# A change to a kernel

A Trainium2 kernel in raw Bass. Each change is traced through the code before it is run; then its result is given, and at the end why.

## The inputs

The reference program's inputs, by name, type and shape:

~~~text
x: float32 [8, 512, 512]
ctx_1024: float32 [8, 512, 512]
L0_attn_W_attn: float32 [512, 1536]
L0_attn_b_attn: float32 [1536]
L0_attn_W_proj: float32 [512, 512]
L0_attn_b_proj: float32 [512]
L0_attn_q_gamma: float32 [32]
L0_attn_q_beta: float32 [32]
L0_attn_k_gamma: float32 [32]
L0_attn_k_beta: float32 [32]
L0_xattn_Wq: float32 [512, 512]
L0_xattn_bq: float32 [512]
L0_xattn_Wk: float32 [512, 512]
L0_xattn_bk: float32 [512]
L0_xattn_Wv: float32 [512, 512]
L0_xattn_bv: float32 [512]
L0_xattn_Wo: float32 [512, 512]
L0_xattn_bo: float32 [512]
L0_ffn_w_gate: float32 [2048, 512]
L0_ffn_w_up: float32 [2048, 512]
L0_ffn_w_down: float32 [512, 2048]
~~~

## The kernel

This version passes the check below. Parts that the changes do not touch are left out, as marked.

~~~python
from contextlib import ExitStack
import numpy as np
import concourse.bass as bass
from concourse import mybir
F32 = mybir.dt.float32
F32R = mybir.dt.float32r
BF16 = mybir.dt.bfloat16
FP8 = mybir.dt.float8e4
ALU = mybir.AluOpType
ACT = mybir.ActivationFunctionType
AXX = mybir.AxisListType.X
P = 128
NB, S, D = 8, 512, 512
H, HD = 16, 32
F = 2048
NT = S // P
NC = D // P
HG = P // HD
NG = H // HG
NF = F // 512
KF = F // P
ROUNDS = 4
SLOTS = NG * NT
SCALE = float(HD) ** -0.5
EPS = 1e-5
MAGIC = 1.5 * 2.0 ** 23
MASKED = -1e30
RING = 3
REPLACED = -3e38
LAG = 20
FIRST, LAST = -7, SLOTS * (NB - 1) + LAG + 29
CELLS = 2 * HG
NS = NB * SLOTS
NTILES = NB * NT
NGROUPS = NB * NG
SIGNALS = ["shared_full", "shared_read", "score_full", "score_read", "turned_full", "turned_read",
# ... lines 37 to 40 left out
def on(n):
    return 0 <= n < NS
def tile_at(s, first):
    b, t = divmod(s - first, SLOTS)
    return NT * b + t if 0 <= b < NB and t < NT else None
def self_tile(s):
    return tile_at(s, 14)
def x1_tile(s):
    return tile_at(s, 15)
def cross_tile(s):
    return tile_at(s, LAG + 15)
def x2_tile(s):
    return tile_at(s, LAG + 16)
def feeds(s):
    x = {-6: (0, 1, 2), -4: (3,)}
    ctx = {15: (0, 1), 16: (2, 3)}
    out = []
    for src, table in (("x", x), ("ctx", ctx)):
        for at, tiles in table.items():
            b, rest = divmod(s - at, SLOTS)
            if rest == 0 and 0 <= b < NB:
                out += [(src, NT * b + t) for t in tiles]
    return out
def self_group(s):
    g = s // NT + 1
    return g if 0 <= g < NGROUPS else None
def cross_group(s):
    g = (s - LAG) // NT + 1
    return g if 0 <= g < NGROUPS else None
def mlp_step(s):
    b, at = divmod(s - (LAG + 17), SLOTS)
    t, r = divmod(at, 3)
    return (NT * b + t, r) if 0 <= b < NB and t < NT else (None, None)
def mlp_chunk(s, early):
    t, r = mlp_step(s)
    return [(t, 2 * r + (not early))] if t is not None and r < 2 else []
def mlp_down(s):
    t, r = mlp_step(s)
    return [t] if t is not None and r == 2 else []
def cells(s):
    u = [[] for _ in range(CELLS)]
    g, q = self_group(s), s % NT
    if g is not None:
        for at, cell, unit in ((0, 0, ("self_qkv", g, 0)), (0, 3, ("self_qkv", g, 1)), (0, 6, ("self_qkv", g, 2)),
                               (1, 1, ("self_qkv", g, 3)), (3, 2, ("self_kT", g)), (3, 3, ("self_qT", g))):
            if at == q:
                u[cell].append(unit)
    g = cross_group(s)
    if g is not None:
        for at, cell, unit in ((1, 5, ("cross_v", g)), (2, 0, ("cross_kT", g)), (2, 3, ("cross_qT", g))):
            if at == q:
                u[cell].append(unit)
    if cross_tile(s) is not None:
        u[0].append(("cross_oT", cross_tile(s)))
        u[1].append(("cross_out", cross_tile(s)))
    if x1_tile(s) is not None:
        u[1].append(("feed", "x1", x1_tile(s)))
    if self_tile(s) is not None:
        u[2].append(("self_oT", self_tile(s)))
        u[3].append(("self_out", self_tile(s)))
    if x2_tile(s) is not None:
        u[4].append(("x2T", x2_tile(s)))
    for early, cell in ((True, 2), (False, 6)):
        for t, n in mlp_chunk(s, early):
            u[cell] += [("gate", t, n), ("up", t, n)]
    for t in mlp_down(s):
        for n in range(NF):
            u[3 + n].append(("hT", t, n))
        u[7].append(("down", t))
    for k, f in enumerate(feeds(s)):
        u[5 + k].append(("feed", *f))
    return u
def items(s):
    return [("self" if k % 2 == 0 else "cross", k // 2) for k in range(CELLS)]
def scored(s, which):
    n = s if which == "self" else s - LAG + 1
    return n if on(n) else None
def turned(s, which):
    n = s - 1 if which == "self" else s - LAG - 1
    return n if on(n) else None
ACT_READS = {"cross_oT": 1, "self_oT": 1, "hT": 1, "x2T": 1, "gate": 2, "up": 1, "self_qkv": 2, "cross_v": 1,
             "self_kT": 2, "cross_kT": 2, "self_qT": 2, "cross_qT": 2, "feed": 1}
STACKED = {"self_kT": 0, "self_qT": 1, "cross_kT": 0, "cross_qT": 1}
LOW_PARTS = ((1, 3), (2, 3))
def search(half, steps):
    return [(r, kind, j) for r, kind in steps for j in (2 * half, 2 * half + 1)]
FIRST_MAX = ((0, "max"),)
ROUND_1 = ((0, "replace"), (1, "max"))
ROUND_2 = ((1, "replace"), (2, "max"))
ROUND_3 = ((2, "replace"), (3, "max"), (3, "replace"))
class Counts:
# ... lines 132 to 134 left out
        self.bank, self.before = {}, {}
# ... lines 136 to 166 left out
    def _add(self, name, label):
        self.order.setdefault(name, {})[label] = len(self.order.get(name, {})) + 1
    def two_before(self, name, label):
        return max(0, self.order[name][label] - 2)
    def parity(self, name, label):
        return self.order[name][label] % 2
    def plan(self, name, label):
        self._add(name, label)
    def upto(self, name, label, each=1):
        return each * self.order.get(name, {}).get(label, 0)
    def step(self, name, label, each=1):
        self.given[name] = self.given.get(name, 0) + 1
        assert self.order[name][label] == self.given[name], (name, label)
        return each
    def end(self):
        for name, labels in self.order.items():
            assert self.given.get(name, 0) == len(labels), (name, self.given.get(name, 0), len(labels))
def decoder_layer(nc, x, ctx_in, W_attn, b_attn, W_proj, b_proj, q_gamma, q_beta, k_gamma, k_beta,
                  Wq, bq, Wk, bk, Wv, bv, Wo, bo, w_gate, w_up, w_down, out):
    x_rows = x.rearrange("b s d -> (b s) d")
    ctx_rows = ctx_in.rearrange("b s d -> (b s) d")
    out_rows = out.rearrange("b s d -> (b s) d")
    wa_dram = nc.dram_tensor("wa_by_group", (NG, P, NC, 3, P), F32, kind="Internal").ap()
    wc_dram = nc.dram_tensor("wc_by_group", (NG, P, NC, 3, P), F32, kind="Internal").ap()
    x1_rows = nc.dram_tensor("x1_rows", (NB * S, D), F32, kind="Internal").ap()
    x2_rows = nc.dram_tensor("x2_rows", (NB * S, D), F32, kind="Internal").ap()
    with ExitStack() as keep:
        def sb(name, shape, dt=F32, stack=keep):
            return stack.enter_context(nc.sbuf_tensor(name, shape, dt))
        def sem(name, stack=keep):
            return stack.enter_context(nc.semaphore(name))
        banks = [keep.enter_context(nc.psum_tensor(f"bank{k}", [P, 512], F32)) for k in range(8)]
# ... lines 199 to 227 left out
        part = [sb(f"part{k}", [P, 2, S], F32R) for k in range(2)]
# ... lines 229 to 232 left out
        PT = [sb(f"PT{k}", [P, S]) for k in range(2)]
# ... lines 234 to 245 left out
        xres, rown = sb("xres", [P, D]), sb("rown", [P, D])
        x1res = sb("x1res", [P, D])
# ... lines 248 to 253 left out
        x2t = sb("x2t", [P, D])
        hh = sb("hh", [P, NF, 512])
        hmx, hcol = sb("hmx", [P, NF]), sb("hcol", [P, 4])
        hT = sb("hT", [P, KF, P], BF16)
        x2res = sb("x2res", [P, D])
# ... lines 259 to 265 left out
            def _(dve):
                for v in (*sv, *cv):
                    dve.memset(v[:, :, :, HD:HD + 1], 1.0)
        def pipeline():
            C = Counts()
# ... lines 271 to 275 left out
            slots = range(FIRST, LAST + 1)
            def rows(ap, t):
                return ap[t * P:(t + 1) * P, :]
            fs = [f for s in slots for f in feeds(s)]
# ... lines 280 to 317 left out
            for s in slots:
# ... lines 319 to 327 left out
                        C.plan("dve_rows", (k, t))
                    for k in range(3):
                        C.plan("pool_rows", ("quant", t, k))
                t = cross_tile(s)
                if t is not None:
                    for k in ("x2", "stats", "aggr"):
                        C.plan("dve_rows", (k, t))
                    for k in range(6):
                        C.plan("pool_rows", ("ln", t, k))
                for t in mlp_down(s - 1):
                    C.plan("h_dve", ("out", t))
                for early, at in ((False, s - 1), (True, s)):
                    for t, n in mlp_chunk(at, early):
                        C.plan("h_pool", ("t1", t, n))
                        C.plan("h_pool", ("r", t, n))
                        C.plan("h_pool", ("h", t, n))
                        C.plan("h_dve", ("max", t, n))
                        if n == NF - 1:
                            for k in ("amax", "clip", "inv"):
                                C.plan("h_dve", (k, t))
                            C.plan("h_pool", ("scale", t))
                            for q in range(NF):
                                C.plan("h_pool", ("q", t, q))
            def freed(eng, u):
                b = C.before[u]
                if b is None:
                    return
                if b[0] in ACT_READS:
                    eng.wait_ge(shared_read, upto("shared_read", (b, ACT_READS[b[0]] - 1)))
                elif b[0] == "cross_out":
                    eng.wait_ge(dve_rows, upto("dve_rows", ("x2", b[1])))
                elif b[0] == "self_out":
                    eng.wait_ge(x1_stats, upto("x1_stats", ("x1", b[1])))
                else:
                    eng.wait_ge(h_dve, upto("h_dve", ("out", b[1])))
            def copied(eng, u, heads=range(HG)):
                k = STACKED[u[0]]
                for j in heads:
                    eng.wait_ge(part_out[k][j], upto(f"part_out{k}_{j}", (u, 3), 16))
            def ssq_group(u):
                return u[1] if u[0] == "self_qT" else min(NGROUPS - 1, u[1] + LAG // NT)
            def four(ap):
                return ap.rearrange("p (c n) -> p c n", c=4)
            with nc.Block() as block:
                @block.sync
                def _(sp):
                    def load_weights(which, g, before):
                        if before:
                            sp.wait_ge(shared_full, upto("shared_full", before))
                        sp.dma_start(w_group[:].rearrange("p c (k n) -> p c k n", k=3),
                                     (wa_dram if which == "self" else wc_dram)[g % NG]).then_inc(
                                         w_in, step("w_in", (which, g), 16))
                    def load_feed(f):
                        src, t = f
                        n = ring[f]
                        if n >= RING:
                            sp.wait_ge(shared_full, upto("shared_full", ("feed", *fs[n - RING])))
                        sp.dma_start(feed[n % RING][:], rows(x_rows if src == "x" else ctx_rows, t)).then_inc(
                            feed_in[n % RING], step(f"feed_in{n % RING}", f, 16))
                    def store_y(t):
                        sp.wait_ge(h_dve, upto("h_dve", ("out", t)))
                        sp.dma_start(rows(out_rows, t), x2res[:]).then_inc(y_out, step("y_out", t, 16))
                    def copy_part(u, j):
                        k, stack = STACKED[u[0]], stack_of[u[0]]
                        which = u[0].split("_")[0]
                        sp.wait_ge(score_full, upto("score_full", (which, NT * u[1] - 1, j)))
                        sp.wait_ge(shared_read, upto("shared_read", (u, 0)))
                        sp.wait_ge(part_low, upto("part_low", u))
                        for r in range(4):
                            sp.dma_start(stack[r * HD:(r + 1) * HD, j, :].bitcast(F32),
                                         part[k][j * HD:(j + 1) * HD, int(r in LOW_PARTS[k]), :].bitcast(F32)).then_inc(
                                             part_out[k][j], step(f"part_out{k}_{j}", (u, r), 16))
                    pending = list(fs)
                    done = 0
                    for s in slots:
                        done += len(feeds(s - 1))
                        while pending and ring[pending[0]] - RING < done:
                            load_feed(pending.pop(0))
                        t = x1_tile(s)
                        if t is not None:
                            sp.wait_ge(x1_stats, upto("x1_stats", ("x1", t)))
                            sp.dma_start(rows(x1_rows, t), xres[:]).then_inc(x1_out, step("x1_out", t, 16))
                        t = x2_tile(s)
                        if t is not None:
                            sp.wait_ge(dve_rows, upto("dve_rows", ("x2", t)))
                            sp.dma_start(rows(x2_rows, t), x2t[:]).then_inc(x2_out, step("x2_out", t, 16))
                        t = cross_tile(s)
                        if t is not None:
                            if t:
                                sp.wait_ge(dve_rows, upto("dve_rows", ("x2", t - 1)))
                            sp.wait_ge(x1_out, upto("x1_out", t, 16))
                            sp.dma_start(x1res[:], rows(x1_rows, t)).then_inc(x1res_in, step("x1res_in", t, 16))
                        t = self_tile(s)
                        if t is not None:
                            if t:
                                sp.wait_ge(x1_out, upto("x1_out", t - 1, 16))
                                sp.wait_ge(x1_norm, upto("x1_norm", (t - 1, 4)))
                            sp.dma_start(xres[:], rows(x_rows, t)).then_inc(xres_in, step("xres_in", t, 16))
                        for t in mlp_down(s):
                            sp.wait_ge(x2_out, upto("x2_out", t, 16))
                            if t:
                                sp.wait_ge(y_out, upto("y_out", t - 1, 16))
                            sp.dma_start(x2res[:], rows(x2_rows, t)).then_inc(x2res_in, step("x2res_in", t, 16))
                        for at, which, g, before in loads:
                            if at == s:
                                load_weights(which, g, before)
                        mine = [u for cell in cells(s) for u in cell if u[0] in STACKED]
                        if mine:
                            k_unit, q_unit = mine
                            for unit, j in ((k_unit, 0), (k_unit, 1), (q_unit, 0), (q_unit, 1),
                                            (k_unit, 2), (q_unit, 2), (k_unit, 3), (q_unit, 3)):
                                copy_part(unit, j)
                        for t in mlp_down(s - 1):
                            store_y(t)
                    sp.wait_ge(x1_out, 16 * NTILES)
                    sp.wait_ge(x2_out, 16 * NTILES)
                    sp.wait_ge(y_out, 16 * NTILES)
                @block.tensor
                def _(pe):
                    def free(name, read, label):
                        if C.two_before(name, label):
                            pe.wait_ge(read, C.two_before(name, label))
                    def out_of(which, m):
                        at = 0 if which == "self" else 256
                        return out_ps[m % 2][:, at:at + HG * (HD + 1)]
                    def bank_free(s):
                        if on(s - 3):
                            pe.wait_ge(so_norm, upto("so_norm", s - 3))
                        if on(s - LAG - 3):
                            pe.wait_ge(co_norm, upto("co_norm", s - LAG - 3))
                    def probs(s, which, j):
                        m = turned(s, which)
# ... lines 460 to 488 left out
                    def scores(s, which, j):
# ... lines 490 to 497 left out
                        if which == "self":
                            pe.matmul(ps[:, 0:(qt + 1) * P], sq_stack[:, j, qt * P:(qt + 1) * P], sk_stack[:, j, 0:(qt + 1) * P],
                                      start=True, stop=False)
                            pe.matmul(ps[:, qt * P:(qt + 1) * P], ident16[:], mask16[:], start=False,
                                      stop=True).then_inc(score_full, step("score_full", label))
                        else:
                            pe.matmul(ps[:], cq_stack[:, j, qt * P:(qt + 1) * P], ck_stack[:, j, :], start=True,
                                      stop=True).then_inc(score_full, step("score_full", label))
                    def turn(ps, src):
                        for c in range(4):
                            mm = pe.transpose(ps[:, c * P:(c + 1) * P], src(c), ident[:])
                        return mm
                    def unit(u, s):
                        ps = shared_ps[C.bank[u]]
                        freed(pe, u)
                        kind = u[0]
                        if kind == "cross_oT":
                            pe.wait_ge(co_norm, upto("co_norm", SLOTS * (u[1] // NT) + SLOTS - NT + u[1] % NT))
                            mm = turn(ps, lambda c: co[:, u[1] % NT, c * P:(c + 1) * P])
                        elif kind == "self_oT":
                            pe.wait_ge(so_norm, upto("so_norm", SLOTS * (u[1] // NT) + SLOTS - NT + u[1] % NT))
                            mm = turn(ps, lambda c: so[:, u[1] % NT, c * P:(c + 1) * P])
                        elif kind in ("cross_out", "self_out"):
# ... lines 521 to 537 left out
                        elif kind == "down":
                            pe.wait_ge(shared_read, upto("shared_read", (("hT", u[1], NF - 1), 0)))
                            for c in range(KF):
                                mm = pe.matmul(ps[:], hT[:, c, :], wdT[:, c, :], start=c == 0, stop=c == KF - 1)
# ... lines 542 to 606 left out
                        def read(k, *a, **kw):
                            return act.activation(*a, **kw).then_inc(shared_read, step("shared_read", (u, k)))
# ... lines 609 to 657 left out
                    def copy_turned(s, which, j):
                        m = turned(s, which)
                        label = (which, m, j)
                        k, n = C.parity("turned_full", label), (m % NT + 1) * P if which == "self" else S
                        act.wait_ge(turned_full, upto("turned_full", label))
                        act.activation(PT[k][:, 0:n], turned_ps[k][:, 0:n], ACT.Copy).then_inc(
                            turned_read, step("turned_read", label))
                    def copy_scores(s, which, j):
                        m = scored(s, which)
                        label = (which, m, j)
                        k, n = C.parity("score_full", label), (m % NT + 1) * P if which == "self" else S
                        dst = sP[j // 2][:, j % 2, 0:n] if which == "self" else cS[m % 2][j][:]
                        act.wait_ge(score_full, upto("score_full", label))
                        act.activation(dst, score_ps[k][:, 0:n], ACT.Copy).then_inc(score_read, step("score_read", label))
                    def self_exp(m, j):
                        if on(m):
                            p = sP[j // 2][:, j % 2, 0:(m % NT + 1) * P]
                            act.wait_ge(sbias, upto("sbias", (m, j // 2)))
                            act.activation(p, p, ACT.Exp, bias=snb[:, j:j + 1], scale=SCALE).then_inc(sexp, step("sexp", (m, j)))
                    def cross_exp(c, j):
                        if on(c):
                            act.wait_ge(cbias, upto("cbias", (c, j // 2)))
                            act.wait_ge(topk, upto("topk", (c, 0, "replace", j)))
                            act.activation(cS[c % 2][j][:], cS[c % 2][j][:], ACT.Exp, bias=cnb[c % 2][:, j:j + 1],
                                           scale=SCALE).then_inc(cexp, step("cexp", (c, j)))
                    def rest_exp(c, j):
                        if on(c):
                            act.wait_ge(topk, upto("topk", (c, ROUNDS - 1, "replace", j)))
                            act.activation(cW[j][:], cW[j][:], ACT.Exp, bias=cnb[c % 2][:, j:j + 1],
                                           scale=SCALE).then_inc(crest, step("crest", (c, j)))
# ... lines 688 to 719 left out
                def _(dve):
                    def top(c, half, steps):
                        if not on(c):
                            return
                        for r, kind, j in search(half, steps):
                            src = cS[c % 2][j] if r == 0 else cW[j]
                            if kind == "max":
                                if r == 0:
                                    dve.wait_ge(score_read, upto("score_read", ("cross", c, j)))
                                    dve.wait_ge(cbias, upto("cbias", (c - 1, half)))
                                    dve.wait_ge(topk, upto("topk", (c - 1, ROUNDS - 1, "replace", j)))
                                else:
                                    dve.wait_ge(topk, upto("topk", (c, r - 1, "replace", j)))
                                dve.max(top8[:, j, r, :], src[:]).then_inc(topk, step("topk", (c, r, "max", j)))
                            else:
                                dve.wait_ge(topk, upto("topk", (c, r, "max", j)))
                                if r == 0:
                                    dve.wait_ge(cprob, upto("cprob", (c - 1, j)))
                                dve.match_replace(cW[j][:], top8[:, j, r, :], src[:], REPLACED).then_inc(
                                    topk, step("topk", (c, r, "replace", j)))
                    def norms(s):
# ... lines 741 to 754 left out
                        for k, n, o_t, unit in ((0, m, so, "self_oT"), (1, c, co, "cross_oT")):
# ... lines 756 to 758 left out
                            if b and g == 0:
                                dve.wait_ge(shared_full, upto("shared_full", (unit, NT * (b - 1) + qt)))
                            mult = dve.tensor_tensor(o_t[:, qt, g * P:(g + 1) * P].rearrange("p (h d) -> p h d", h=HG),
                                                     o[:, k, :, 0:HD], rr[:, k, :].unsqueeze(2).to_broadcast([P, HG, HD]),
# ... lines 763 to 767 left out
                    def cross_rows(s):
# ... lines 769 to 771 left out
                        dve.wait_ge(shared_full, upto("shared_full", ("cross_out", t)))
                        dve.wait_ge(x1res_in, upto("x1res_in", t, 16))
                        if t:
                            dve.wait_ge(x2_out, upto("x2_out", t - 1, 16))
                            dve.wait_ge(pool_rows, upto("pool_rows", ("ln", t - 1, 5)))
                        dve.tensor_tensor(x2t[:], shared_ps[C.bank[("cross_out", t)]][:], x1res[:], ALU.add).then_inc(
                            dve_rows, step("dve_rows", ("x2", t)))
                        dve.wait_ge(dve_rows, upto("dve_rows", ("x2", t)))
                        dve.bn_stats(mstat[:], x2t[:]).then_inc(dve_rows, step("dve_rows", ("stats", t)))
                        dve.wait_ge(dve_rows, upto("dve_rows", ("stats", t)))
                        dve.bn_aggr(mv[:], mstat[:]).then_inc(dve_rows, step("dve_rows", ("aggr", t)))
                    def self_rows(s):
                        t = self_tile(s)
                        if t is None:
                            return
                        dve.wait_ge(shared_full, upto("shared_full", ("self_out", t)))
                        dve.wait_ge(xres_in, upto("xres_in", t, 16))
                        dve.tensor_tensor(xres[:], shared_ps[C.bank[("self_out", t)]][:], xres[:], ALU.add).then_inc(
                            x1_stats, step("x1_stats", ("x1", t)))
                        dve.wait_ge(x1_stats, upto("x1_stats", ("x1", t)))
                        dve.bn_stats(x1stat[:], xres[:]).then_inc(x1_stats, step("x1_stats", ("stats", t)))
                        dve.wait_ge(x1_stats, upto("x1_stats", ("stats", t)))
                        if t:
                            dve.wait_ge(x1_norm, upto("x1_norm", (t - 1, 4)))
                        dve.bn_aggr(x1mv[:], x1stat[:]).then_inc(x1_stats, step("x1_stats", ("aggr", t)))
                    def row_scale(s):
                        t = x2_tile(s)
# ... lines 799 to 802 left out
                        if t:
                            dve.wait_ge(pool_rows, upto("pool_rows", ("quant", t - 1, 2)))
                        dve.tensor_reduce(a, rown[:], AXX, ALU.max, apply_absolute_value=True).then_inc(
                            dve_rows, step("dve_rows", ("amax", t)))
                        dve.wait_ge(dve_rows, upto("dve_rows", ("amax", t)))
                        dve.tensor_scalar(a, a, 1e-5, 1.0 / 127.0, ALU.max, ALU.mult).then_inc(
                            dve_rows, step("dve_rows", ("clip", t)))
                        dve.wait_ge(dve_rows, upto("dve_rows", ("clip", t)))
                        dve.reciprocal(mcol[:, 7:8], a).then_inc(dve_rows, step("dve_rows", ("inv", t)))
                    def mlp(s, early):
                        for t, n in mlp_chunk(s, early):
                            dve.wait_ge(h_pool, upto("h_pool", ("h", t, n)))
                            dve.tensor_reduce(hmx[:, n:n + 1], hh[:, n, :], AXX, ALU.max, apply_absolute_value=True).then_inc(
                                h_dve, step("h_dve", ("max", t, n)))
                            if n == NF - 1:
                                dve.wait_ge(h_dve, upto("h_dve", ("max", t, n)))
                                if t:
                                    dve.wait_ge(h_pool, upto("h_pool", ("q", t - 1, NF - 1)))
                                dve.tensor_reduce(hcol[:, 0:1], hmx[:], AXX, ALU.max).then_inc(h_dve, step("h_dve", ("amax", t)))
                                dve.wait_ge(h_dve, upto("h_dve", ("amax", t)))
                                dve.tensor_scalar(hcol[:, 1:2], hcol[:, 0:1], 1e-5, 1.0 / 127.0, ALU.max, ALU.mult).then_inc(
                                    h_dve, step("h_dve", ("clip", t)))
                                dve.wait_ge(h_dve, upto("h_dve", ("clip", t)))
                                dve.reciprocal(hcol[:, 2:3], hcol[:, 1:2]).then_inc(h_dve, step("h_dve", ("inv", t)))
                    def down(s):
                        for t in mlp_down(s):
                            dve.wait_ge(shared_full, upto("shared_full", ("down", t)))
                            dve.wait_ge(x2res_in, upto("x2res_in", t, 16))
                            dve.wait_ge(h_pool, upto("h_pool", ("scale", t)))
                            dve.scalar_tensor_tensor(x2res[:], shared_ps[C.bank[("down", t)]][:], hcol[:, 3:4], x2res[:],
                                                     ALU.mult, ALU.add).then_inc(h_dve, step("h_dve", ("out", t)))
                    def feed_stats_of(s):
                        for f in feeds(s):
                            if f[0] == "ctx":
                                continue
                            n, p = ring[f], normed.index(f)
                            dve.wait_ge(feed_in[n % RING], upto(f"feed_in{n % RING}", f, 16))
                            if p:
                                dve.wait_ge(feed_stats, upto("feed_stats", (normed[p - 1], 1)))
                            dve.bn_stats(fstat[:], feed[n % RING][:]).then_inc(feed_stats, step("feed_stats", (f, 0)))
                            dve.wait_ge(feed_stats, upto("feed_stats", (f, 0)))
                            if p >= RING:
                                dve.wait_ge(feed_pool, upto("feed_pool", (normed[p - RING], 4)))
                            dve.bn_aggr(fmv[p % RING][:], fstat[:]).then_inc(feed_stats, step("feed_stats", (f, 1)))
                    def sum_squares(s):
                        g = self_group(s)
                        if s % NT == 2 and g is not None:
                            dve.wait_ge(sq_done, upto("sq_done", g))
                            dve.wait_ge(shat_done, upto("shat_done", g - 1))
                            dve.tensor_reduce(srs[:], ssq.rearrange("p (r d) -> p r d", d=HD), AXX, ALU.add).then_inc(
                                sumsq_done, step("sumsq_done", g))
                    def self_maxima(s, half):
                        if on(s):
                            n = (s % NT + 1) * P
                            dve.wait_ge(score_read, upto("score_read", ("self", s, 2 * half + 1)))
                            dve.wait_ge(sbias, upto("sbias", (s - 1, half)))
                            dve.reduce_max(smx[:, 2 * half:2 * half + 2], sP[half][:, :, 0:n], AXX).then_inc(
                                smax, step("smax", (s, half)))
                    for s in slots:
# ... lines 862 to 866 left out
                        norms(s)
                        mlp(s - 1, False)
                        down(s - 1)
                        top(c, 0, ROUND_2)
                        row_scale(s)
                        cross_rows(s)
                        top(c, 0, ROUND_3)
                        top(c, 1, FIRST_MAX)
                        self_maxima(s, 0)
                        self_rows(s)
                        top(c, 1, ROUND_1)
                        feed_stats_of(s + 1)
                        top(c, 1, ROUND_2)
                        mlp(s, True)
                        top(c, 1, ROUND_3)
                @block.gpsimd
                def _(pool):
                    def layer_norm(dst, src, mvt, col, name, sem_, label, ready):
                        ready()
                        pool.tensor_scalar(col[:, 0:1], mvt[:, 1:2], 1.0, EPS, ALU.mult, ALU.add).then_inc(sem_, step(name, label(0)))
                        pool.wait_ge(sem_, upto(name, label(0)))
                        pool.tensor_tensor(col[:, 1:2], col[:, 0:1], minus_half[:, 0:1], ALU.pow).then_inc(sem_, step(name, label(1)))
                        pool.wait_ge(sem_, upto(name, label(1)))
                        pool.tensor_tensor(col[:, 2:3], mvt[:, 0:1], col[:, 1:2], ALU.mult).then_inc(sem_, step(name, label(2)))
                        pool.wait_ge(sem_, upto(name, label(2)))
                        pool.tensor_scalar(col[:, 3:4], col[:, 2:3], -1.0, 0.0, ALU.mult, ALU.add).then_inc(sem_, step(name, label(3)))
                        pool.wait_ge(sem_, upto(name, label(3)))
                        return pool.tensor_scalar(dst, src, col[:, 1:2], col[:, 3:4], ALU.mult, ALU.add)
                    def rows_ln(s):
# ... lines 896 to 898 left out
                        def ready():
                            pool.wait_ge(dve_rows, upto("dve_rows", ("aggr", t)))
                            if t:
                                pool.wait_ge(shared_full, upto("shared_full", ("x2T", t - 1)))
                                pool.wait_ge(pool_rows, upto("pool_rows", ("quant", t - 1, 2)))
                            if t % NT == 0:
                                pool.wait_ge(shared_full, upto("shared_full", ("feed", "x1", min(NTILES - 1, t + 2 * NT - 1))))
                        layer_norm(rown[:], x2t[:], mv, mcol, "pool_rows", pool_rows, lambda k: ("ln", t, k), ready).then_inc(
                            pool_rows, step("pool_rows", ("ln", t, 4)))
                        pool.wait_ge(pool_rows, upto("pool_rows", ("ln", t, 4)))
                        pool.tensor_scalar(mcol[:, 4:5], wscale[:, 0:1], 0.5, 0.0, ALU.mult, ALU.add).then_inc(
                            pool_rows, step("pool_rows", ("ln", t, 5)))
                    def rows_quant(s):
# ... lines 912 to 914 left out
                        k = t % NT
                        pool.wait_ge(dve_rows, upto("dve_rows", ("inv", t)))
                        pool.wait_ge(pool_rows, upto("pool_rows", ("ln", t, 5)))
                        if t >= NT:
                            pool.wait_ge(shared_read, upto("shared_read", (("gate", t - NT, NF - 1), 1)))
                        pool.tensor_tensor(gate_scale[:, k, 0:1], up_amax[:, k:k + 1], mcol[:, 4:5], ALU.mult).then_inc(
                            pool_rows, step("pool_rows", ("quant", t, 0)))
# ... lines 922 to 926 left out
                    def x1_ln(s):
# ... lines 928 to 930 left out
                        def ready():
                            pool.wait_ge(x1_stats, upto("x1_stats", ("aggr", t)))
                            if t:
                                pool.wait_ge(x1_norm, upto("x1_norm", (t - 1, 4)))
                                pool.wait_ge(shared_full, upto("shared_full", ("feed", "x1", t - 1)))
                            if t % NT == 0 and t >= 2 * NT:
                                pool.wait_ge(shared_full, upto("shared_full", ("x2T", t - NT - 1)))
                        layer_norm(rown[:], xres[:], x1mv, x1col, "x1_norm", x1_norm, lambda k: (t, k), ready).then_inc(
                            x1_norm, step("x1_norm", (t, 4)))
                    def silu(s, early):
                        for t, n in mlp_chunk(s, early):
                            pool.wait_ge(shared_read, upto("shared_read", (("gate", t, n), 1)))
                            pool.tensor_scalar(th[:], th[:], 1.0, 1.0, ALU.add, ALU.mult).then_inc(h_pool, step("h_pool", ("t1", t, n)))
                            pool.wait_ge(h_pool, upto("h_pool", ("t1", t, n)))
                            pool.tensor_tensor(hh[:, n, :], th[:], hh[:, n, :], ALU.mult).then_inc(
                                h_pool, step("h_pool", ("r", t, n)))
                            pool.wait_ge(h_pool, upto("h_pool", ("r", t, n)))
                            pool.wait_ge(shared_read, upto("shared_read", (("up", t, n), 0)))
                            pool.tensor_tensor(hh[:, n, :], hh[:, n, :], uc[:], ALU.mult).then_inc(
                                h_pool, step("h_pool", ("h", t, n)))
                    def inner_quant(s):
                        for t, n in mlp_chunk(s, False):
                            if n == NF - 1:
                                pool.wait_ge(h_dve, upto("h_dve", ("inv", t)))
                                if t:
                                    pool.wait_ge(h_dve, upto("h_dve", ("out", t - 1)))
                                pool.tensor_tensor(hcol[:, 3:4], hcol[:, 1:2], wscale[:, 2:3], ALU.mult).then_inc(
                                    h_pool, step("h_pool", ("scale", t)))
                                for q in range(NF):
                                    pool.tensor_scalar(hh[:, q, :], hh[:, q, :], hcol[:, 2:3], MAGIC, ALU.mult, ALU.add).then_inc(
                                        h_pool, step("h_pool", ("q", t, q)))
                    def squares(s):
                        g = self_group(s)
                        if s % NT == 1 and g is not None:
                            pool.wait_ge(shared_read, upto("shared_read", (("self_qkv", g, NT - 1), 0)))
                            pool.wait_ge(sumsq_done, upto("sumsq_done", g - 1))
                            x_ = sx[:].rearrange("p t k n -> p (t k n)")
                            if g:
                                copied(pool, ("self_qT", g - 1))
                            pool.tensor_tensor(ssq, x_, x_, ALU.mult).then_inc(sq_done, step("sq_done", g))
# ... lines 971 to 984 left out
                    def low_parts(units):
                        for u in units:
                            if u[0] in STACKED:
                                both = part[STACKED[u[0]]]
                                pool.wait_ge(shared_read, upto("shared_read", (u, 1)))
                                pool.tensor_tensor(both[:, 1, :], both[:, 1, :].bitcast(F32), both[:, 0, :].bitcast(F32),
                                                   ALU.subtract).then_inc(part_low, step("part_low", u))
                    def probability(m, j):
                        if on(m):
                            pool.wait_ge(crest, upto("crest", (m, j)))
                            pool.tensor_tensor(cS[m % 2][j][:], cS[m % 2][j][:], cW[j][:], ALU.subtract).then_inc(
                                cprob, step("cprob", (m, j)))
                    def cross_bias(c, half):
                        if on(c):
                            pool.wait_ge(topk, upto("topk", (c, 0, "max", 2 * half + 1)))
                            pool.wait_ge(crest, upto("crest", (c - 2, 2 * half + 1)))
                            pool.tensor_scalar(cnb[c % 2][:, 2 * half:2 * half + 2], top8[:, 2 * half:2 * half + 2, 0, 0],
                                               -SCALE, 0.0, ALU.mult, ALU.add).then_inc(cbias, step("cbias", (c, half)))
                    def self_bias(s, half):
                        if on(s):
                            pool.wait_ge(smax, upto("smax", (s, half)))
                            pool.wait_ge(sexp, upto("sexp", (s - 1, 2 * half + 1)))
                            pool.tensor_scalar(snb[:, 2 * half:2 * half + 2], smx[:, 2 * half:2 * half + 2], -SCALE, 0.0,
                                               ALU.mult, ALU.add).then_inc(sbias, step("sbias", (s, half)))
                    def feed_ln(s):
                        for f in feeds(s):
                            if f[0] == "ctx":
                                continue
                            n, p = ring[f], normed.index(f)
                            def ready():
                                pool.wait_ge(feed_stats, upto("feed_stats", (f, 1)))
                                if p >= RING:
                                    pool.wait_ge(feed_pool, upto("feed_pool", (normed[p - RING], 4)))
                            layer_norm(feed[n % RING][:], feed[n % RING][:], fmv[p % RING], fcol[p % RING], "feed_pool", feed_pool, lambda k: (f, k),
                                       ready).then_inc(feed_pool, step("feed_pool", (f, 4)))
# ... lines 1020 to 1042 left out
def setup(nc, T):
# ... lines 1044 to 1047 left out
    with ExitStack() as tmp:
        def sb(name, shape, dt=F32):
            return tmp.enter_context(nc.sbuf_tensor(name, shape, dt))
        def sem(name):
            return tmp.enter_context(nc.semaphore(name))
# ... lines 1053 to 1062 left out
        NBIAS = 4 + 3 * NG
# ... lines 1064 to 1098 left out
            def _(pool):
                pool.memset(ident[:], 0.0).then_inc(s_const, 1)
                pool.memset(mask16[:], 0.0).then_inc(s_const, 1)
                pool.memset(ones16[:], 1.0)
                pool.memset(minus_half[:], -0.5)
                pool.wait_ge(s_const, 2)
                pool.affine_select(out=ident[:], in_=ident[:], compare_op=ALU.not_equal, fill=1.0, base=0,
                                   pattern=[[-1, P]], channel_multiplier=1).then_inc(s_const, 1)
                pool.affine_select(out=mask16[:], in_=mask16[:], compare_op=ALU.is_ge, fill=MASKED, base=0,
                                   pattern=[[-1, P]], channel_multiplier=1).then_inc(s_const, 1)
                pool.wait_ge(s_const, 3)
                pool.tensor_copy(ident16[:], ident[:])
# ... lines 1111 to 1141 left out
            def _(pe):
                pe.wait_ge(s_const, 3)
                for k in range(4):
                    pe.wait_ge(s_x[k % 2], 16 * (k // 2 + 1))
                    for o in range(NC):
                        n = k * NC + o
                        if n >= 2:
                            pe.wait_ge(s_xa, n - 1)
                        for c in range(NC):
                            mm = pe.transpose(banks[n % 2][:, c * P:(c + 1) * P], wx[k % 2][:, o, c * P:(c + 1) * P], ident[:])
                        mm.then_inc(s_xp, 1)
# ... lines 1153 to 1166 left out
    with ExitStack() as tmp:
        def sem(name):
            return tmp.enter_context(nc.semaphore(name))
        natural = [tmp.enter_context(nc.sbuf_tensor(f"wnat{k}", [P, 16, 512], F32)) for k in range(3)]
        scratch = tmp.enter_context(nc.sbuf_tensor("scratch", [P, F], BF16))
        ones32 = tmp.enter_context(nc.sbuf_tensor("ones32b", [P, P], F32))
        sums = tmp.enter_context(nc.sbuf_tensor("sums", [P, 3, 4], F32))
        sum3 = tmp.enter_context(nc.sbuf_tensor("sum3", [P, 3], F32))
        winv = tmp.enter_context(nc.sbuf_tensor("winv", [P, 3], F32))
# ... lines 1176 to 1180 left out
            def _(sp):
                for k, w in enumerate((T["w_gate"], T["w_up"])):
                    sp.dma_start(natural[k][:], w.rearrange("(o p) n -> p o n", p=P)).then_inc(s_in[k], 16)
                sp.dma_start(natural[2][:].rearrange("p (a q) n -> p a (q n)", a=4),
                             T["w_down"].rearrange("(a p) n -> p a n", p=P)).then_inc(s_in[2], 16)
            @block.gpsimd
            def _(pool):
                pool.memset(ones32[:], 1.0).then_inc(s_one, 1)
            @block.scalar
            def _(act):
                def absolute(k):
                    act.wait_ge(s_in[k], 16)
                    for q in range(4):
                        n = 4 * k + q
                        if n:
                            act.wait_ge(s_abs, n)
                        act.activation(scratch[:].rearrange("p (a n) -> p a n", a=4), natural[k][:, 4 * q:4 * q + 4, :],
                                       ACT.Abs, accum_out=sums[:, k, q:q + 1]).then_inc(s_abs, 1)
# ... lines 1199 to 1242 left out
NAMES = ["x", "ctx_1024", "L0_attn_W_attn", "L0_attn_b_attn", "L0_attn_W_proj", "L0_attn_b_proj",
# ... lines 1244 to 1246 left out
def kernel(**inputs):
# ... lines 1248 to 1251 left out
    for name in NAMES:
        a = np.ascontiguousarray(inputs[name])
        arrays[f"in_{name}"] = a
        args.append(nc.dram_tensor(f"in_{name}", a.shape, mybir.dt.from_np(a.dtype), kind="ExternalInput").ap())
    out = nc.dram_tensor("out_y", (NB, S, D), F32, kind="ExternalOutput").ap()
# ... lines 1257 to 1260 left out
~~~

## The check

Each version is built for the chip and then run in the instruction-level simulator with its race detector on. The run must end, and the outputs must be finite and agree with the reference within bounds. A version can fail by a data race, a semaphore race, a deadlock, NaN or inf, wrong values, a read of memory that it has not written, or a refusal by the build. The simulator fills memory that was never written with NaN and refuses most reads of bytes that still belong to an earlier tile.

## Change 1, to the kernel above

~~~diff
--- before.py
+++ after.py
@@ -47,10 +47,29 @@
     return tile_at(s, 14)
 def x1_tile(s):
     return tile_at(s, 15)
+def schedule(b):
+    def dense(first):
+        chunks = [(first + 3 * t + r, early) for t in range(NT) for r in range(2) for early in (True, False)]
+        ends = tuple(first + 3 * t + 2 for t in range(NT))
+        return chunks, ends, ends
+    if b == NB - 1:
+        return ((15, 16, 17, 18), *dense(17))
+    if b == NB - 2:
+        return ((15, 17, 18, 19), *dense(20))
+    chunks = [(20, True), (20, False), (21, True), (21, False), (22, False), (23, True), (24, True), (24, False),
+              (25, False), (26, True), (27, True), (29, True), (31, True), (32, True), (32, False), (33, True)]
+    return (15, 17, 18, 19), chunks, (22, 25, 30, 35), (23, 25, 30, 37)
+def planned(s, part, entry, tiles=NT):
+    out = []
+    for b in range(NB):
+        for i, at in enumerate(schedule(b)[part]):
+            if at == entry(s - LAG - SLOTS * b):
+                out.append(tiles * b + i)
+    return out
 def cross_tile(s):
-    return tile_at(s, LAG + 15)
+    return next(iter(planned(s, 0, lambda at: at)), None)
 def x2_tile(s):
-    return tile_at(s, LAG + 16)
+    return cross_tile(s - 1)
 def feeds(s):
     x = {-6: (0, 1, 2), -4: (3,)}
     ctx = {15: (0, 1), 16: (2, 3)}
@@ -67,22 +86,22 @@
 def cross_group(s):
     g = (s - LAG) // NT + 1
     return g if 0 <= g < NGROUPS else None
-def mlp_step(s):
-    b, at = divmod(s - (LAG + 17), SLOTS)
-    t, r = divmod(at, 3)
-    return (NT * b + t, r) if 0 <= b < NB and t < NT else (None, None)
 def mlp_chunk(s, early):
-    t, r = mlp_step(s)
-    return [(t, 2 * r + (not early))] if t is not None and r < 2 else []
+    return [divmod(i, NF) for i in planned(s, 1, lambda at: (at, early), NT * NF)]
+def mlp_inner(s):
+    return planned(s, 2, lambda at: at)
 def mlp_down(s):
-    t, r = mlp_step(s)
-    return [t] if t is not None and r == 2 else []
+    return planned(s, 3, lambda at: at)
 def cells(s):
     u = [[] for _ in range(CELLS)]
-    g, q = self_group(s), s % NT
+    q = s % NT
+    g = s // NT + 2
+    if q == 3 and 0 <= g < NGROUPS:
+        u[5].append(("self_qkv", g, 0))
+    g = self_group(s)
     if g is not None:
-        for at, cell, unit in ((0, 0, ("self_qkv", g, 0)), (0, 3, ("self_qkv", g, 1)), (0, 6, ("self_qkv", g, 2)),
-                               (1, 1, ("self_qkv", g, 3)), (3, 2, ("self_kT", g)), (3, 3, ("self_qT", g))):
+        for at, cell, unit in ((0, 2, ("self_qkv", g, 1)), (0, 5, ("self_qkv", g, 2)),
+                               (1, 3, ("self_qkv", g, 3)), (3, 2, ("self_kT", g)), (3, 3, ("self_qT", g))):
             if at == q:
                 u[cell].append(unit)
     g = cross_group(s)
@@ -97,15 +116,16 @@
         u[1].append(("feed", "x1", x1_tile(s)))
     if self_tile(s) is not None:
         u[2].append(("self_oT", self_tile(s)))
-        u[3].append(("self_out", self_tile(s)))
+        u[4 if q == 2 else 3].append(("self_out", self_tile(s)))
     if x2_tile(s) is not None:
         u[4].append(("x2T", x2_tile(s)))
+    for t in mlp_inner(s):
+        for n in range(NF):
+            u[3 + n].append(("hT", t, n))
     for early, cell in ((True, 2), (False, 6)):
         for t, n in mlp_chunk(s, early):
             u[cell] += [("gate", t, n), ("up", t, n)]
     for t in mlp_down(s):
-        for n in range(NF):
-            u[3 + n].append(("hT", t, n))
         u[7].append(("down", t))
     for k, f in enumerate(feeds(s)):
         u[5 + k].append(("feed", *f))
@@ -334,9 +354,9 @@
                         C.plan("dve_rows", (k, t))
                     for k in range(6):
                         C.plan("pool_rows", ("ln", t, k))
-                for t in mlp_down(s - 1):
-                    C.plan("h_dve", ("out", t))
                 for early, at in ((False, s - 1), (True, s)):
+                    for t in mlp_down(s - 1) if early else ():
+                        C.plan("h_dve", ("out", t))
                     for t, n in mlp_chunk(at, early):
                         C.plan("h_pool", ("t1", t, n))
                         C.plan("h_pool", ("r", t, n))
@@ -403,31 +423,6 @@
                         done += len(feeds(s - 1))
                         while pending and ring[pending[0]] - RING < done:
                             load_feed(pending.pop(0))
-                        t = x1_tile(s)
-                        if t is not None:
-                            sp.wait_ge(x1_stats, upto("x1_stats", ("x1", t)))
-                            sp.dma_start(rows(x1_rows, t), xres[:]).then_inc(x1_out, step("x1_out", t, 16))
-                        t = x2_tile(s)
-                        if t is not None:
-                            sp.wait_ge(dve_rows, upto("dve_rows", ("x2", t)))
-                            sp.dma_start(rows(x2_rows, t), x2t[:]).then_inc(x2_out, step("x2_out", t, 16))
-                        t = cross_tile(s)
-                        if t is not None:
-                            if t:
-                                sp.wait_ge(dve_rows, upto("dve_rows", ("x2", t - 1)))
-                            sp.wait_ge(x1_out, upto("x1_out", t, 16))
-                            sp.dma_start(x1res[:], rows(x1_rows, t)).then_inc(x1res_in, step("x1res_in", t, 16))
-                        t = self_tile(s)
-                        if t is not None:
-                            if t:
-                                sp.wait_ge(x1_out, upto("x1_out", t - 1, 16))
-                                sp.wait_ge(x1_norm, upto("x1_norm", (t - 1, 4)))
-                            sp.dma_start(xres[:], rows(x_rows, t)).then_inc(xres_in, step("xres_in", t, 16))
-                        for t in mlp_down(s):
-                            sp.wait_ge(x2_out, upto("x2_out", t, 16))
-                            if t:
-                                sp.wait_ge(y_out, upto("y_out", t - 1, 16))
-                            sp.dma_start(x2res[:], rows(x2_rows, t)).then_inc(x2res_in, step("x2res_in", t, 16))
                         for at, which, g, before in loads:
                             if at == s:
                                 load_weights(which, g, before)
@@ -437,8 +432,33 @@
                             for unit, j in ((k_unit, 0), (k_unit, 1), (q_unit, 0), (q_unit, 1),
                                             (k_unit, 2), (q_unit, 2), (k_unit, 3), (q_unit, 3)):
                                 copy_part(unit, j)
+                        t = cross_tile(s)
+                        if t is not None:
+                            sp.wait_ge(dve_rows, upto("dve_rows", ("x2", t)))
+                            sp.dma_start(rows(x2_rows, t), x2t[:]).then_inc(x2_out, step("x2_out", t, 16))
+                        t = cross_tile(s + 1)
+                        if t is not None:
+                            if t:
+                                sp.wait_ge(dve_rows, upto("dve_rows", ("x2", t - 1)))
+                            sp.wait_ge(x1_out, upto("x1_out", t, 16))
+                            sp.dma_start(x1res[:], rows(x1_rows, t)).then_inc(x1res_in, step("x1res_in", t, 16))
+                        t = self_tile(s)
+                        if t is not None:
+                            sp.wait_ge(x1_stats, upto("x1_stats", ("x1", t)))
+                            sp.dma_start(rows(x1_rows, t), xres[:]).then_inc(x1_out, step("x1_out", t, 16))
                         for t in mlp_down(s - 1):
                             store_y(t)
+                        for t in mlp_down(s + 1):
+                            sp.wait_ge(x2_out, upto("x2_out", t, 16))
+                            if t:
+                                sp.wait_ge(y_out, upto("y_out", t - 1, 16))
+                            sp.dma_start(x2res[:], rows(x2_rows, t)).then_inc(x2res_in, step("x2res_in", t, 16))
+                        t = self_tile(s + 1)
+                        if t is not None:
+                            if t:
+                                sp.wait_ge(x1_out, upto("x1_out", t - 1, 16))
+                                sp.wait_ge(x1_norm, upto("x1_norm", (t - 1, 4)))
+                            sp.dma_start(xres[:], rows(x_rows, t)).then_inc(xres_in, step("xres_in", t, 16))
                     sp.wait_ge(x1_out, 16 * NTILES)
                     sp.wait_ge(x2_out, 16 * NTILES)
                     sp.wait_ge(y_out, 16 * NTILES)
@@ -873,8 +893,8 @@
                         top(c, 0, ROUND_3)
                         top(c, 1, FIRST_MAX)
                         self_maxima(s, 0)
+                        top(c, 1, ROUND_1)
                         self_rows(s)
-                        top(c, 1, ROUND_1)
                         feed_stats_of(s + 1)
                         top(c, 1, ROUND_2)
                         mlp(s, True)
@@ -949,7 +969,7 @@
                             pool.tensor_tensor(hh[:, n, :], hh[:, n, :], uc[:], ALU.mult).then_inc(
                                 h_pool, step("h_pool", ("h", t, n)))
                     def inner_quant(s):
-                        for t, n in mlp_chunk(s, False):
+                        for t, n in mlp_chunk(s, True) + mlp_chunk(s, False):
                             if n == NF - 1:
                                 pool.wait_ge(h_dve, upto("h_dve", ("inv", t)))
                                 if t:
~~~

### Trace

1. The diff, in order.
- `schedule(b)` and `planned` are new and drive `cross_tile`, `x2_tile`, `mlp_chunk`, `mlp_down` and the new `mlp_inner`.
- `cells`: `self_qkv(g,0)` moves to cell 5 of the slot before. `self_qkv` 1, 2 and 3 move cells. `self_out` takes cell 4 when q==2. `hT` follows `mlp_inner` and precedes `gate`.
- Plan: `("out", t)` of `h_dve` sits between the False and the True chunks.
- SP: the stores of `xres` and `x2t` and the loads of `xres`, `x1res` and `x2res` move to the slot's end, with loads one slot ahead.
- DVE: `top(c, 1, ROUND_1)` goes before `self_rows`.
- Pool: `inner_quant` also takes True chunks.

2. Schedule by hand, b=0, slots relative to LAG=20. Sixteen chunks give divmod(i,4).
- t0 uses 20T, 20F, 21T, 21F, with inner 22 and down 23.
- t1 uses 22F, 23T, 24T, 24F, with inner 25 and down 25.
- t2 uses 25F, 26T, 27T, 29T, with inner 30 and down 30.
- t3 uses 31T, 32T, 32F, 33T, with inner 35 and down 37.
- b=1 starts its chunks at 36T; its n=3 is at 37F and its inner at 38.
- b=6 has dense(20): downs 22, 25, 28, 31. b=7 starts at 17+16=33 on that scale.
- b=7 ends with down at 28, absolute 112+20+28=160. LAST=112+20+29=161, so `mlp_down(s - 1)` at 161 still stores it. No slot gives one tile function two tiles, so `next(iter(...))` drops none.

3. Can `gate` of the next tile overwrite `hh` before `hT` reads it? At 22, `hT` n=0..3 sit in cells 3..6 and `gate` t1 is in cell 6. The reordered loop appends `hT` first, so PE transposes before the new gate. At 25 it is the same. At 35 and 36 a slot separates them. The ACT wait for the `hh` write is left out, but the order that it needs is kept.

4. Can `hT` be overwritten before a delayed `down`? Down t0 is at 23 and the next `hT` at 25; down t3 is at 37 cell 7 and the next `hT` at 38 cell 3. All are later in PE order.

5. Does the `h_dve` order match the plan? In DVE slot 38, `mlp(s - 1, False)` issues max, amax, clip and inv of t4, then `down(s - 1)` issues out t3. The plan visits False chunks, then out, then True chunks. At slot 26, max(t2,0) comes before out t1 in both. The `step` assertions hold.

6. Can scale t4 destroy `hcol[:,3:4]` before down t3 reads it? `inner_quant` waits `h_dve` for `("out", t - 1)`, which is out t3. Out t3 waits only `shared_full` of down t3, `x2res_in` and scale t3, so no circle arises. Clip t4 is preceded by the wait on `("q", t - 1, NF - 1)`, which follows scale t3.

7. True chunks in `inner_quant`: n=3 comes at 29T and 33T for b up to 5. The plan puts scale and the four q right behind h. Neither slot has a second chunk, so calling `inner_quant(s)` after both silus gives that order. The Pool loop itself is left out.

8. SP transfers. `x2res`: loads at 22, 24, 29, 36 and stores at 24, 26, 31, 38. In slot 24, `store_y(t0)` precedes the load of t1, which waits `y_out` of t0. In slot 38, store t3 precedes the load for down 39.
- `xres`: the store waits `("x1", t)`; the next load waits `x1_out` t-1 and `x1_norm` (t-1,4), so its readers are done.
- `x1res`: the load waits x2 of t-1.
- `x2t`: DVE waits `x2_out` t-1 before the next write.
- Each of these semaphores has one transfer in flight, so the full increment of 16 is what is waited for, as the Trainium skill's DMA page requires.

9. Could SP block its own producers? Each late wait is on work of slot s, while the loads that slot needs were issued at the end of s-1. The first `xres` load is at s=13 for self tile 14. `copy_part` waits the score of cell 6 for self and of cell 7 for cross, and nothing in those cells needs SP's later work. The `xres` load at slot end meets the `x1_norm` wait that used to stand near the next slot's start; the feed loads and the `x2res` load have changed sides, and the feed ring runs ahead: x3 is loaded in slot 11 and its statistics are read late in DVE's slot 11.

10. `self_qkv(g,0)` now runs at slot 4g-5. g=0 gives s=-5, after x tiles 0..2 at -6, so its input exists. In steady slots, kT and qT of g-1 are in cells 2 and 3 and the new unit is in cell 5, so `sx` is written after its transposes if ACT waits for them. That wait is left out. `cross_qT`, the last user of `w_group`, is at q==2 cell 3, before it. The `loads` list is left out. A load no earlier than q==0 would hang SP's copy behind PE, but the printed lines do not show such a load. The number of `sv` buffers is left out too. The previous write, at 4g-4 cell 0, already came before the last probabilities of group g-2, which a two-buffer layout could hardly survive.

11. Do `rown` and the quantizer columns stay ordered? `rows_ln` with t%4==0 waits the x1 feed of t+7, at slot 34 cell 1, before cross slot 35. `x1_ln` waits x2T of t-5, long done. `gate_scale` waits gate(t-NT,3): t3's chunk is at 33 and the next rewrite comes with x2T around 36. Closed by these waits.

12. Does the DVE swap make a circle? `ROUND_1` of half 1 waits `cprob` of (c-1, 2) and (c-1, 3). In slot 15, `self_out` is in cell 3 and cell 5 now holds `self_qkv` and a feed. If two shared banks alternate, that feed waits for `self_rows`, now behind those probabilities. They need `rest_exp` of c-1, whose place in the ACT loop is left out; its top-k inputs were issued a slot earlier on DVE. If ACT runs it before cell 5, the chain moves. The printed lines show no closed circle, but this remains the weakest link.

13. New bank coupling at slot 26: the unit that reuses down's bank waits out t1, which follows max(t2,0). That needs silu of slot 25's gate and up, already issued by PE in cell 6 before `down`. It drains without slot 26's units, as far as the lines show.

14. Weighing. Planning order, buffer reuse, the final slot and the DMA chains all close. The riskiest new access is the ACT write for `self_qkv(g,0)` beside kT/qT of g-1, with PE's cell order 2, 3, 5 closing the part that is printed. What remains is a possible deadlock through left-out lines (loads, exponentials). The forecast is a pass, with a hang as the main alternative.

Verdict before the run: it passes the check (chance of passing: 74 in 100).

### Result

The version deadlocked.

~~~text
DeadlockException: Deadlock detected!
simulate(): machine quiescent with 6 timeline(s) still parked — deadlock:
  Core 0: SP waits for an instruction of its own.
  Core 0: SP is stuck at I-5088 (DMACopy, kernel.py:455): y_out (Sem162) is 368 and must be >= 384. SP I-5146 (DMACopy, kernel.py:409) would add 16, but comes 41 instructions after this wait, on the same engine; 8 more instructions would add to it.
  Core 0: ACT is stuck at I-35734 (Activation, kernel.py:691): score_full (Sem126) is 992 and must be >= 993. PE I-24262 (Matmult, kernel.py:524) would add 1, but comes 1 instruction after I-24261, where PE is stuck; 31 more instructions would add to it.
  Core 0: PE is stuck at I-24261 (EventSemaphore, just before kernel.py:524): part_out0_0 (Sem166) is 3968 and must be >= 4032. SP I-5092 (DMACopy, kernel.py:417) would add 16, but comes 2 instructions after I-5088, where SP is stuck; 7 more instructions would add to it.
  Core 0: DVE is stuck at I-48771 (EventSemaphore, just before kernel.py:852): x2res_in (Sem161) is 384 and must be >= 400. SP I-5088 (DMACopy, kernel.py:455) would add 16, but SP is stuck at it; 7 more instructions would add to it.
  Core 0: PL is stuck at I-55000 (EventSemaphore, just before kernel.py:1021): topk (Sem135) is 3814 and must be >= 3826. DVE I-48774 (MatchReplace, kernel.py:758) would add 1, but comes 2 instructions after I-48771, where DVE is stuck; 281 more instructions would add to it.
~~~

## Trying a fix

SP's `x2res` load waits for `y_out` 384, the stores of tiles 0 to 23, and `y_out` is 368, 23 stores. The missing store comes 41 instructions later on SP itself. DVE waits for `x2res_in` 400, the load of tile 24. Tile 23 (b=5) has its down at 80+20+37=137; tile 24 (b=6, `dense(20)`) at 96+20+22=138. `for t in mlp_down(s + 1):` issues load 24 in slot 137, but `mlp_down(s - 1)` stores tile 23 in slot 138. Step 8 did not check this boundary. A load has to follow the previous store even when downs are one slot apart. Issuing it in its own down's slot does that and keeps the schedule; DVE needs it only in the next slot. The `xres` and `x1res` loads wait for nothing stored later.

~~~diff
--- before.py
+++ after.py
@@ -449,5 +449,5 @@
                         for t in mlp_down(s - 1):
                             store_y(t)
-                        for t in mlp_down(s + 1):
+                        for t in mlp_down(s):
                             sp.wait_ge(x2_out, upto("x2_out", t, 16))
                             if t:
~~~

In slot 138 SP now stores tile 23 and then loads tile 24, while DVE consumes the load in its slot 139. Every other pair of downs is at least two slots apart and keeps the same order. The load still waits for `x2_out` and `y_out`, so no buffer race opens. SP's earlier waits in the slot concern work that precedes DVE's next slot. A second deadlock in the last two batches, hidden so far, is the main risk. Chance of passing: 85 in 100.

The patched version passed the check.

The run confirms that the ring on SP is gone and that it hid no second deadlock; the patched version was not run on a chip. The patch cures the fault and keeps the schedule. It gives up the one-slot lead of the `x2res` load for all 32 tiles, though only tile 24 needed that. Another place would be the first down of block 6, at 23 instead of 22 with its `mlp_inner` slot left at 22, untested. `dense` returns one tuple `ends` for both, so the two would have to be split: at 23, `gate` of the next tile in cell 2 would come before `hT` in cells 3 to 6.

## Why change 1 failed

The deciding rule, from the code and the message, is that an in-order engine cannot pass a wait whose increment it issues later. A chip would hang too: the DMA page of the Trainium skill says that a semaphore wait happens on the issuing sequencer before dispatch.

Before the change, spacing alone protected these lines. The load stood in its own down's slot, ahead of the store at that slot's end, so a gap of one would have hung there too; downs were at least 3 slots apart.

The trace in hindsight. Step 8 went wrong. It tested `x2res` with loads "22, 24, 29, 36" and "load for down 39", the steady boundary between blocks. It did not test the boundary where the formula changes, although step 2 had already written down "down 37" and b=6's "downs 22, 25, 28, 31"; 22+16 = 38 is the slot right after 37.

The failing version's loop needs a gap of at least two slots between consecutive downs, since the load runs at d-1 and the store at d+1, with the store first within a slot. The patched version loads at d, so a gap of one is enough.

Step 9's "Each late wait is on work of slot s" is false: the `y_out` wait at the end of slot 137 is on SP's own store of slot 138. Step 14's "the DMA chains all close" repeats this. Steps 10 and 12 placed the remaining deadlock risk in left-out lines, while the cycle lay wholly in printed ones.

To carry over. When an in-order engine issues both a load and the store that the load waits for, and a change moves either of them or alters the spacing of the tiles, compute the slot gap between every pair of consecutive tiles, above all where one block's schedule hands over to a different one.
